# A change to a kernel

A Trainium2 kernel in raw Bass. Each change is traced through the code before it is run; then its result is given, and at the end why.

## The inputs

The reference program's inputs, by name, type and shape:

~~~text
L0_attn_x: float32 [4, 1024, 128]
L0_attn_Wq: float32 [16, 128, 64]
L0_attn_Wk: float32 [16, 128, 64]
L0_attn_Wv: float32 [16, 128, 64]
L0_attn_proj_w: float32 [128, 1024]
L0_attn_proj_b: float32 [128]
L0_ffn_gate_w: float32 [16, 128]
L0_ffn_gate_bias: float32 [16]
L0_ffn_Wg: float32 [16, 64, 128]
L0_ffn_Wu: float32 [16, 64, 128]
L0_ffn_Wd: float32 [16, 128, 64]
L0_ffn_Ws_g: float32 [128, 128]
L0_ffn_Ws_u: float32 [128, 128]
L0_ffn_Ws_d: float32 [128, 128]
L1_attn_norm_w: float32 [128]
L1_attn_skip_w: float32 [256, 128]
L1_attn_in_w: float32 [256, 128]
L1_attn_conv_w: float32 [256, 4]
L1_attn_conv_b: float32 [256]
L1_attn_wd1: float32 [64, 256]
L1_attn_wd2: float32 [256, 64]
L1_attn_wd2_b: float32 [256]
L1_attn_wb: float32 [16, 256]
L1_attn_wc: float32 [16, 256]
L1_attn_A_log: float32 [256, 16]
L1_attn_W_D: float32 [256]
L1_attn_out_w: float32 [128, 256]
L1_ffn_wr: float32 [128, 8]
L1_ffn_br: float32 [8]
L1_ffn_w1: float32 [8, 128, 512]
L1_ffn_b1: float32 [8, 512]
L1_ffn_w2: float32 [8, 512, 128]
L1_ffn_b2: float32 [8, 128]
~~~

## The kernel

This version passes the check below. Parts that the changes do not touch are left out, as marked.

~~~python
from contextlib import ExitStack
import numpy as np
import concourse.bass as bass
from concourse import mybir
ALU = mybir.AluOpType
ACT = mybir.ActivationFunctionType
AX = mybir.AxisListType
F32 = mybir.dt.float32
BF16 = mybir.dt.bfloat16
P = 128
B, S, E = 4, 1024, 128
NTOK = B * S
TILES = NTOK // P
# ... lines 14 to 16 left out
POS = GROUP_TOK * HEADS
PT = POS // P
TT = GROUP_TOK // PT
PAIRS = HEADS // 2
PARTS = 3
MROWS = PARTS * PT
KAUG = HD + MROWS
class Chain:
    def __init__(self, eng, sem, base=0):
        self.eng, self.sem, self.base, self.n = eng, sem, base, 0
    def __call__(self, ins):
        ins.then_inc(self.sem, 1)
        self.n += 1
# ... lines 30 to 35 stand in the diff
    with ExitStack() as ctx:
        sb = lambda n, s, d=F32: ctx.enter_context(nc.sbuf_tensor(f"{tag}_{n}", s, d))
        sem = lambda n: ctx.enter_context(nc.semaphore(f"{tag}_{n}"))
# ... lines 39 to 43 left out
        turned, evicted, weights_loaded = sem("turned"), sem("evicted"), sem("weights_loaded")
        x_loaded = [sem(f"x_loaded{c}") for c in range(LN_CHUNKS)]
        block = ctx.enter_context(nc.Block())
        rounds = 2 if rms_w is not None else 1
        @block.sync
        def _(sp):
            if x_dram is not None:
                for c in range(LN_CHUNKS):
                    sl = slice(c * CT, (c + 1) * CT)
                    sp.dma_start(x[:, sl], x_dram.rearrange("(t p) e -> p t e", p=P)[:, sl]).then_inc(x_loaded[c], 16)
            for dst, src in loads:
                sp.dma_start(dst, src).then_inc(weights_loaded, 16)
            sp.wait_ge(weights_loaded, 16 * len(loads))
        @block.vector
        def _(dve):
            step = Chain(dve, steps)
            for c in range(LN_CHUNKS):
                if x_dram is not None:
                    dve.wait_ge(x_loaded[c], 16)
                if c >= 2:
                    dve.wait_ge(turned, (c - 1) * CT)
# ... lines 65 to 85 left out
        def _(pool):
            for c in range(LN_CHUNKS):
                for r in range(rounds):
                    pool.wait_ge(var_ready, c * rounds + r + 1)
                    sl = slice(c * CT, (c + 1) * CT)
                    pool.tensor_tensor(st[:, 3, sl], st[:, 2, sl], half[:, 0:CT], ALU.pow).then_inc(rstd_ready, 1)
        @block.tensor
        def _(pe):
            for c in range(LN_CHUNKS):
                pe.wait_ge(norm_ready, c + 1)
                for k in range(CT):
                    n = c * CT + k
                    if k % 4 == 0 and n >= 16:
                        pe.wait_ge(evicted, n // 4 - 3)
                    pe.transpose(ps[:, (n // 4) % 4, (k % 4) * P:(k % 4 + 1) * P], xn[:, c % 2, k, :], ident[:]).then_inc(turned, 1)
        @block.scalar
        def _(act):
            if rms_w is not None:
                act.wait_ge(weights_loaded, 16 * len(loads))
            for q in range(TILES // 4):
                act.wait_ge(turned, 4 * q + 4)
                scale = 1.0 if rms_w is None else rms_w[:, 0:1]
                act.activation(xT[:, q * 512:(q + 1) * 512], ps[:, q % 4, :], ACT.Copy if rms_w is None else ACT.Identity, scale=scale).then_inc(evicted, 1)
def attention_block(nc, xT, wq, wk, wv, identb, mask_qk, mask_kq, row_mask, vd, od):
    with ExitStack() as ctx:
        sb = lambda n, s, d=F32: ctx.enter_context(nc.sbuf_tensor(f"at_{n}", s, d))
        sem = lambda n: ctx.enter_context(nc.semaphore(f"at_{n}"))
        pst = lambda n, s, d=F32: ctx.enter_context(nc.psum_tensor(f"at_{n}", s, d))
        xs = sb("xs", [P, P])
        high = sb("high", [P, 2, 2 * PT, PAIRS, TT], BF16)
        low = sb("low", [P, 2, 2 * PT, PAIRS, TT], BF16)
        q1 = sb("q1", [P, 4, PT, P], BF16)
        q2 = sb("q2", [P, 4, PT, P], BF16)
        k1 = sb("k1", [P, 4, PT, P], BF16)
        k2 = sb("k2", [P, 4, PT, P], BF16)
        zeros = sb("zeros", [P, PT, P], BF16)
        vs = sb("vs", [P, HEADS * HD])
        vp = sb("vp", [P, 4, PT, HD + 1])
        rmax = sb("rmax", [P, PT])
        rest = sb("rest", [P, PT])
        mparts = sb("mparts", [P, PARTS, PT], BF16)
        prob = sb("prob", [P, 2, PT * P])
        rden = sb("rden", [P, 4])
        outs = sb("outs", [P, 2, PT, HD])
# ... lines 130 to 143 left out
        score_ps, probs = sem("score_ps"), sem("probs")
        pv_done = sem("pv_done")
        recip, out_ready = sem("recip"), sem("out_ready")
        o_stored = [[sem(f"o_stored{a}{b}") for b in range(2)] for a in range(2)]
        v_stored = sem("v_stored")
        v_loaded = [sem(f"v_loaded{a}") for a in range(2)]
        block = ctx.enter_context(nc.Block())
        FREE = [0, 0, 1, 2, 4, 5, 6, 7]
        ROUNDS = TILES // 2
# ... lines 153 to 173 left out
        def max_pass(pe, slot, g, t):
# ... lines 175 to 178 left out
            pe.wait_ge(tile_max, PT * g + FREE[t])
# ... lines 180 to 192 left out
            pe.transpose(psP[0:MROWS, 0:P // 2].bitcast(BF16), mparts[:].rearrange("p a b -> p (a b)"),
                         identb).then_inc(max_turned, 1)
# ... lines 195 to 201 stand in the diff
                pe.matmul(out, k1[:, slot, j, :], q1[:, slot, t, :], start=j % 4 == 0, stop=False, skip_group_check=True)
                pe.matmul(out, k2[0:KAUG, slot, j, :], q2[0:KAUG, slot, t, :], start=False, stop=j < t,
# ... lines 204 to 210 stand in the diff
                pe.wait_ge(out_ready, 2 * g + t // 4 + 1)
            for j in range(t + 1):
# ... lines 213 to 217 left out
        def _(pe):
# ... lines 219 to 221 left out
            for t in range(PT):
# ... lines 223 to 225 left out
            with pe.Fori(0, ROUNDS) as r:
                for s in range(4):
                    g, tile = 4 * r + s, 2 * r + (s // 2 + 1)
                    for t in range(PT):
# ... lines 230 to 240 left out
                    pv_pass(pe, s, g, 0, PT - 1)
# ... lines 242 to 245 left out
        def pack(dve, slot, tile):
            dve.wait_ge(k_low, tile + 1)
            if not isinstance(tile, int):
                dve.wait_ge(pv_done, 2 * PT * (tile - 1) + 2)
# ... lines 250 to 255 left out
        def reduce_tile(dve, g, t):
            dve.wait_ge(max_ps, PT * g + t + 1)
            dve.tensor_reduce(rmax[:, t:t + 1], psM[:, banks(t):banks(t) + (t + 1) * P], AX.X, ALU.max).then_inc(tile_max, 1)
        def split_max(dve, g):
            dve.wait_ge(tile_max, PT * g + PT)
# ... lines 261 to 270 left out
        def place_max(dve, slot, g):
            dve.wait_ge(max_turned, g + 1)
            src = psP[0:MROWS, 0:P // 2].bitcast(BF16).unsqueeze(1).broadcast_to([MROWS, PT, P])
# ... lines 274 to 280 stand in the diff
            dve.tensor_tensor(outs[:, s % 2, 4 * h:4 * h + 4, :], acc[:, :, 0:HD], bc(rden[:], HD), ALU.mult).then_inc(out_ready, 1)
            dve.wait_ge(out_ready, 2 * g + h + 3)
        @block.vector
        def _(dve):
# ... lines 285 to 288 left out
            for t in range(PT):
# ... lines 290 to 292 left out
            with dve.Fori(0, ROUNDS) as r:
                for s in range(4):
                    g, tile = 4 * r + s, 2 * r + (s // 2 + 1)
                    for t in range(PT):
# ... lines 297 to 306 left out
        def exp_tile(act, g, t):
            act.wait_ge(score_ps, PT * g + t + 1)
            act.wait_ge(pv_done, PT * g + t + 1)
            act.activation(prob[:, t % 2, 0:(t + 1) * P], psS[:, banks(t):banks(t) + (t + 1) * P], ACT.Exp,
                           scale=HD ** -0.5).then_inc(probs, 1)
# ... lines 312 to 323 left out
        def _(act):
            act.activation(xs[:], xT[:, 0:P], ACT.Copy).then_inc(xs_ready, 1)
            upper_part(act, 0, 0)
            upper_part(act, 1, 0)
            v_to_sbuf(act, 0)
            with act.Fori(0, ROUNDS) as r:
                for s in range(4):
                    g, tile = 4 * r + s, 2 * r + (s // 2 + 1)
                    for t in range(PT):
                        exp_tile(act, g, t)
                        if s % 2 == 0 and t in (1, 3):
                            upper_part(act, t // 2, tile)
                        if s % 2 == 0 and t == 5:
                            v_to_sbuf(act, tile)
        def turn_v(sp, slot, tile):
            sp.wait_ge(v_out, tile + 1)
            rows = vd[bass.ds(tile * P, P), :]
            sp.dma_start(rows, vs[:]).then_inc(v_stored, 16)
            sp.wait_ge(v_stored, 16 * tile + 16)
            for h in range(2):
                for t in range(PT):
                    src = vd[bass.ds(tile * P + (h * GROUP_TOK + t * TT), TT), :].rearrange("x (i d) -> i x d", i=HEADS)
                    sp.dma_start(vp[:, slot + h, t, 0:HD], src).then_inc(v_loaded[slot // 2], 16)
        def store_outs(sp, s, g, h):
            sp.wait_ge(out_ready, 2 * g + h + 3)
            for t in range(4 * h, 4 * h + 4):
                dst = od[bass.ds(g * GROUP_TOK + t * TT, TT), :].rearrange("x (i d) -> i x d", i=HEADS)
# ... lines 351 to 356 stand in the diff
                for s in range(4):
                    g, tile = 4 * r + s, 2 * r + (s // 2 + 1)
                    store_outs(sp, s, g, 0)
                    if s % 2 == 0:
                        turn_v(sp, (s + 2) % 4, tile)
# ... lines 362 to 368 stand in the diff
        def _(pool):
            pool.memset(k2[HD:KAUG], 1.0).then_inc(setup, 1)
            pool.wait_ge(setup, 1)
            pool.memset(q2[HD:KAUG], 0.0).then_inc(setup, 1)
            pool.wait_ge(setup, 2)
            pool.memset(zeros[HD:KAUG], 0.0).then_inc(setup, 1)
            pool.wait_ge(setup, 3)
            pool.memset(vp[:, :, :, HD:HD + 1], 1.0).then_inc(setup, 1)
            pool.sem_inc(pv_done, 2)
            pool.sem_inc(out_ready, 2)
            pool.wait_ge(setup, 4)
            pool.sem_inc(rows_clear, 4)
            with pool.Fori(0, ROUNDS) as r:
                for s in range(4):
                    pool.wait_ge(score_ps, PT * (4 * r + s) + PT)
                    pool.tensor_tensor(q2[HD:KAUG, s], zeros[HD:KAUG], zeros[HD:KAUG], ALU.add).then_inc(rows_clear, 1)
                    pool.wait_ge(rows_clear, 4 * r + s + 5)
V_LOADS = 2 * PT * 16
def projection_block(nc, x, wp, bias, od, ident):
    with ExitStack() as ctx:
        sb = lambda n, s, d=F32: ctx.enter_context(nc.sbuf_tensor(f"pr_{n}", s, d))
        sem = lambda n: ctx.enter_context(nc.semaphore(f"pr_{n}"))
# ... lines 391 to 396 left out
        turned, o_turned, y_ps, added, biased = sem("turned"), sem("o_turned"), sem("y_ps"), sem("added"), sem("biased")
        block = ctx.enter_context(nc.Block())
# ... lines 399 to 407 stand in the diff
        @block.tensor
        def _(pe):
            with pe.Fori(0, ROUNDS) as r:
                for s in range(2):
                    pe.wait_ge(loaded[s], 16 * r + 16)
                    for k in range(KC):
                        ins = pe.transpose(psT[:, s, k * P:(k + 1) * P], o[:, s, k, :], ident[:])
# ... lines 415 to 421 stand in the diff
        @block.scalar
# ... lines 423 to 430 stand in the diff
            dve.tensor_tensor(x[:], x[:], bias.unsqueeze(1).broadcast_to([P, TILES, E]), ALU.add).then_inc(biased, 1)
# ... lines 432 to 438 stand in the diff
    sh = list(v.shape)[:-1]
# ... lines 440 to 453 left out
def moe0_block(nc, x, xT, wgate, gbias, lower4, lower16, wg, wu, wd, sel, ident, identb):
    NE, TOPK, SCALE = 16, 4, 2.5
    NP_ = NE // 2
    NC = NP_ + 1
    with ExitStack() as ctx:
        sb = lambda n, s, d=F32: ctx.enter_context(nc.sbuf_tensor(f"m0_{n}", s, d))
        sem = lambda n: ctx.enter_context(nc.semaphore(f"m0_{n}"))
        cwT = sb("cwT", [PARTS * NE, NTOK], BF16)
        with ExitStack() as rc:
# ... lines 463 to 469 left out
            logits, scored, steps, turned, evicted, parts_ready = (rc.enter_context(nc.semaphore(f"r0_{n}")) for n in (
                "logits", "scored", "steps", "turned", "evicted", "parts_ready"))
            block = rc.enter_context(nc.Block())
            @block.tensor
            def _(pe):
                for k in range(TILES):
                    ins = pe.matmul(psL[:, k, :], xT[:, k * P:(k + 1) * P], wgate[:], start=k == 0, stop=k == TILES - 1, skip_group_check=True)
                ins.then_inc(logits, 1)
                pe.wait_ge(parts_ready, 1)
                for k in range(TILES):
                    if k % 8 == 0 and k >= 32:
                        pe.wait_ge(evicted, k // 8 - 3)
                    out = psW[0:PARTS * NE, k // 8, :].bitcast(BF16)[:, (k % 8) * P:(k % 8 + 1) * P]
                    pe.transpose(out, parts[:, k].rearrange("p a b -> p (a b)"), identb).then_inc(turned, 1)
            @block.scalar
            def _(act):
                act.wait_ge(logits, 1)
                act.activation(scores[:], psL[:], ACT.Sigmoid).then_inc(scored, 1)
                for q in range(TILES // 8):
                    act.wait_ge(turned, 8 * q + 8)
                    act.activation(cwT[:, q * 1024:(q + 1) * 1024], psW[0:PARTS * NE, q, :].bitcast(BF16), ACT.Copy).then_inc(evicted, 1)
            @block.vector
            def _(dve):
# ... lines 493 to 519 left out
                dve.sem_inc(parts_ready, 1)
# ... lines 521 to 526 left out
        psT = ctx.enter_context(nc.psum_tensor("m0_psT", [P, TB], F32))
# ... lines 528 to 553 stand in the diff
        @block.scalar
        def _(act):
# ... lines 556 to 565 stand in the diff
            with dve.Fori(0, BLOCKS) as r:
                for c in range(NC):
# ... lines 568 to 584 stand in the diff
def mamba_block(nc, x, xT, skip_w, in_w, conv_w, conv_b, wdbc, wd2, wd2_b, a_log, w_d, out_w, sel32, ident, passed):
    CH, NS, KW, RANK = 2, 16, 4, 64
    PAD = KW - 1
    with ExitStack() as ctx:
        sb = lambda n, s, d=F32: ctx.enter_context(nc.sbuf_tensor(f"mb_{n}", s, d))
        u = sb("u", [P, CH, NTOK])
        gate = sb("gate", [P, CH, NTOK])
        delta = sb("delta", [P, CH, NTOK])
        bcT = sb("bcT", [PARTS * 2 * NS, NTOK], BF16)
        aneg = sb("aneg", [P, CH, NS])
        with ExitStack() as c1:
            sb1 = lambda n, s, d=F32: c1.enter_context(nc.sbuf_tensor(f"mc_{n}", s, d))
            sem = lambda n: c1.enter_context(nc.semaphore(f"mc_{n}"))
            xin = sb1("xin", [P, CH, PAD + S])
            conv = sb1("conv", [P, 2, S])
            ps = c1.enter_context(nc.psum_tensor("mc_ps", [P, 2, CH, TB], F32))
            psi = c1.enter_context(nc.psum_tensor("mc_psi", [P, 2, CH, TB], F32))
# ... lines 602 to 619 stand in the diff
            @block.scalar
            def _(act):
                act.wait_ge(pads, 1)
# ... lines 623 to 636 stand in the diff
            @block.vector
# ... lines 638 to 645 stand in the diff
                            if k == 0:
# ... lines 647 to 650 left out
                            ins.then_inc(conv_ready if k == KW - 1 else taps, 1)
# ... lines 652 to 654 left out
        with ExitStack() as c2:
            sb2 = lambda n, s, d=F32: c2.enter_context(nc.sbuf_tensor(f"md_{n}", s, d))
            sem = lambda n: c2.enter_context(nc.semaphore(f"md_{n}"))
            z1 = sb2("z1", [RANK, 2, TB])
            pos, mag = sb2("pos", [P, 2, CH, TB]), sb2("mag", [P, 2, CH, TB])
            middle, rest = sb2("middle", [2 * NS, TB], BF16), sb2("rest", [2 * NS, TB])
            psA = c2.enter_context(nc.psum_tensor("md_psA", [P, TB], F32))
            psZ = c2.enter_context(nc.psum_tensor("md_psZ", [P, 2, CH, TB], F32))
# ... lines 663 to 680 stand in the diff
            @block.scalar
            def _(act):
                with act.Fori(0, BLOCKS // 2) as r:
# ... lines 684 to 690 stand in the diff
                        act.wait_ge(exp_ready, n + 1)
                        act.activation(mag[:, s], mag[:, s], ACT.Ln, bias=1.0).then_inc(log_ready, 1)
            @block.vector
            def _(dve):
# ... lines 695 to 720 stand in the diff
            sb3 = lambda n, s, d=F32: c3.enter_context(nc.sbuf_tensor(f"ms_{n}", s, d))
            sem = lambda n: c3.enter_context(nc.semaphore(f"ms_{n}"))
            du = sb3("du", [P, CH, S])
            decay, inject, state, part_y = (sb3(n, [P, 2, S]) for n in ("decay", "inject", "state", "part_y"))
            y = sb3("y", [P, CH, S])
            psB = c3.enter_context(nc.psum_tensor("ms_psB", [P, 2, S], F32))
            psC = c3.enter_context(nc.psum_tensor("ms_psC", [P, 2, S], F32))
# ... lines 728 to 739 stand in the diff
                                                bcT[:, bass.ds(b * S + h * TB, TB)], start=True, stop=True)
                        ins.then_inc(bc_ready, 1)
            @block.scalar
            def _(act):
# ... lines 744 to 750 stand in the diff
            @block.vector
            def _(dve):
                with dve.Fori(0, B) as b:
                    seq = bass.ds(b * S, S)
                    base = UNITS * b
                    dve.tensor_tensor(du[:], delta[:, :, seq], u[:, :, seq], ALU.mult).then_inc(du_ready, 1)
                    dve.wait_ge(du_ready, b + 1)
                    for i in range(UNITS + 2):
                        w = i
                        if w < UNITS:
# ... lines 761 to 784 stand in the diff
                    dve.tensor_tensor(u[:, :, seq], y[:], gate[:, :, seq], ALU.mult).then_inc(ends, 1)
                    dve.wait_ge(ends, 3 * b + 3)
            @block.gpsimd
# ... lines 788 to 795 stand in the diff
            yT = c4.enter_context(nc.sbuf_tensor("mo_yT", [P, 2, TB], F32))
            psY = c4.enter_context(nc.psum_tensor("mo_psY", [P, 2, TB], F32))
# ... lines 798 to 814 stand in the diff
            @block.scalar
            def _(act):
# ... lines 817 to 829 stand in the diff
def moe1_block(nc, x, xT, wr, br, lower8, w1, b1, w2, b2, sel8, ident, identb):
    NE, NC = 8, 32
    with ExitStack() as ctx:
        sb = lambda n, s, d=F32: ctx.enter_context(nc.sbuf_tensor(f"m1_{n}", s, d))
        sem = lambda n: ctx.enter_context(nc.semaphore(f"m1_{n}"))
        hotT = sb("hotT", [NE, NTOK], BF16)
        hotF = sb("hotF", [NE, NTOK])
        with ExitStack() as rc:
# ... lines 838 to 841 left out
            logits, steps, turned, evicted, hot_ready = (rc.enter_context(nc.semaphore(f"r1_{n}")) for n in (
                "logits", "steps", "turned", "evicted", "hot_ready"))
            block = rc.enter_context(nc.Block())
            @block.tensor
            def _(pe):
                for k in range(TILES):
                    ins = pe.matmul(psL[:, k, :], xT[:, k * P:(k + 1) * P], wr[:], start=k == 0, stop=k == TILES - 1, skip_group_check=True)
                ins.then_inc(logits, 1)
                pe.wait_ge(hot_ready, 1)
                for k in range(TILES):
                    if k % 4 == 0 and k >= 16:
                        pe.wait_ge(evicted, 2 * (k // 4 - 3))
                    pe.transpose(psW[0:NE, (k // 4) % 4, (k % 4) * P:(k % 4 + 1) * P], v[:, k, :], ident[:]).then_inc(turned, 1)
            @block.scalar
            def _(act):
                for q in range(TILES // 4):
                    act.wait_ge(turned, 4 * q + 4)
                    src = psW[0:NE, q % 4, :]
                    act.activation(hotT[:, q * 512:(q + 1) * 512], src, ACT.Copy).then_inc(evicted, 1)
                    act.activation(hotF[:, q * 512:(q + 1) * 512], src, ACT.Copy).then_inc(evicted, 1)
            @block.vector
            def _(dve):
                step = Chain(dve, steps)
                dve.wait_ge(logits, 1)
                step(dve.tensor_tensor(v[:], psL[:], br.unsqueeze(1).broadcast_to([P, TILES, NE]), ALU.add))
                rank_steps(step, dve, cnt[:], t[:], v[:], NE, lower8)
                step(dve.tensor_scalar(v[:], cnt[:], 0.5, None, ALU.is_lt))
                dve.sem_inc(hot_ready, 1)
# ... lines 870 to 875 left out
        psT = ctx.enter_context(nc.psum_tensor("m1_psT", [P, TB], F32))
# ... lines 877 to 882 stand in the diff
            with pe.Fori(0, BLOCKS) as r:
                sl = bass.ds(r * TB, TB)
# ... lines 885 to 908 stand in the diff
        @block.scalar
        def _(act):
# ... lines 911 to 929 stand in the diff
    with ExitStack() as ctx:
# ... lines 931 to 942 left out
        with nc.Block() as block:
            @block.sync
            def _(sp):
                sp.dma_start(ident[:], a["ident"]).then_inc(const_loaded, 16)
                sp.dma_start(identb[:], a["identb"]).then_inc(const_loaded, 16)
                sp.wait_ge(const_loaded, 32)
            @block.vector
            def _(dve):
                dve.memset(half[:], -0.5).then_inc(const_ready, 1)
                dve.memset(xT[:, NTOK:], 0.0).then_inc(const_ready, 1)
                dve.wait_ge(const_ready, 2)
        def weights(c, names):
            held = {n: c.enter_context(nc.sbuf_tensor(f"w_{n}", list(a[n].shape), a[n].dtype))[:] for n in names}
# ... lines 956 to 976 left out
        with nc.Block() as block:
            @block.sync
            def _(sp):
# ... lines 980 to 987 stand in the diff
    c["mask_qk"], c["mask_kq"] = mask, np.ascontiguousarray(mask.T)
    rows = np.zeros((MROWS, PT, P), np.float32)
    for r in range(MROWS):
        rows[r, r % PT] = 1
    c["row_mask"] = rows.astype(bf16)
    for n in (4, 8, 16):
        c[f"lower{n}"] = np.tile(np.arange(n - 1, -1, -1, dtype=np.float32), (P, 1))
    sel = np.zeros((3, 16, 8, P), np.float32)
# ... lines 996 to 998 left out
    sel = np.zeros((8, 8, P), np.float32)
# ... lines 1000 to 1002 left out
    sel = np.zeros((3, 32, 32, P), np.float32)
# ... lines 1004 to 1007 left out
def host_weights(d):
    ca = np.ascontiguousarray
    pair = lambda w: ca(np.stack([np.concatenate([w[j], w[j + PAIRS]], 1) for j in range(PAIRS)], 1))
    w = {"wq": pair(d["L0_attn_Wq"]), "wk": pair(d["L0_attn_Wk"]),
         "wv": ca(d["L0_attn_Wv"].transpose(1, 0, 2).reshape(E, HEADS * HD)),
         "wp": ca(d["L0_attn_proj_w"].T.reshape(8, P, E).transpose(1, 0, 2)),
         "bp": ca(np.broadcast_to(d["L0_attn_proj_b"], (P, E)))}
    w["wgate"] = ca(d["L0_ffn_gate_w"].T)
    w["gbias"] = ca(np.broadcast_to(d["L0_ffn_gate_bias"], (P, 16)))
    up = lambda we, ws: ca(np.concatenate([we.reshape(1024, E), ws]).reshape(9, P, E).transpose(2, 0, 1))
    w["wg"], w["wu"] = up(d["L0_ffn_Wg"], d["L0_ffn_Ws_g"]), up(d["L0_ffn_Wu"], d["L0_ffn_Ws_u"])
    w["wd"] = ca(np.concatenate([d["L0_ffn_Wd"].transpose(0, 2, 1).reshape(1024, E), d["L0_ffn_Ws_d"].T]).reshape(9, P, E).transpose(1, 0, 2))
# ... lines 1020 to 1023 left out
    w["wdbc"] = chan(np.concatenate([d["L1_attn_wd1"], d["L1_attn_wb"], d["L1_attn_wc"]]).T)
# ... lines 1025 to 1027 left out
    w["wr"], w["br"] = ca(d["L1_ffn_wr"]), ca(np.broadcast_to(d["L1_ffn_br"], (P, 8)))
# ... lines 1029 to 1033 left out
def kernel(**inputs):
    import concourse.bacc as bacc
    from concourse.bass_utils import run_bass_kernel_spmd
    data = {n: np.asarray(v) for n, v in inputs.items()}
    arrays = {**host_constants(), **host_weights(data)}
    arrays["L0_attn_x"] = np.ascontiguousarray(data["L0_attn_x"].reshape(NTOK, E))
    nc = bacc.Bacc("TRN2", target_bir_lowering=False, num_devices=1)
    arrays = {f"in_{n}": v for n, v in arrays.items()}
    aps = {n[3:]: nc.dram_tensor(n, v.shape, mybir.dt.from_np(v.dtype), kind="ExternalInput").ap() for n, v in arrays.items()}
# ... lines 1043 to 1046 left out
~~~

## The check

Each version is built for the chip and then run in the instruction-level simulator with its race detector on. The run must end, and the outputs must be finite and agree with the reference within bounds. A version can fail by a data race, a semaphore race, a deadlock, NaN or inf, wrong values, a read of memory that it has not written, or a refusal by the build. The simulator fills memory that was never written with NaN and refuses most reads of bytes that still belong to an earlier tile.

## Change 1, to the kernel above

~~~diff
--- before.py
+++ after.py
@@ -30,6 +30,9 @@
         self.eng.wait_ge(self.sem, self.base + self.n)
 def bc(ap, n):
     return ap.unsqueeze(len(ap.shape)).broadcast_to([*ap.shape, n])
+def start_at_one(sp, *sems):
+    for s in sems:
+        sp.sem_inc(s, 1)
 LN_CHUNKS = 4
 CT = TILES // LN_CHUNKS
 def layernorm_block(nc, tag, x, xT, half, ident, keep_norm, loads, x_dram=None, rms_w=None):
@@ -195,7 +198,7 @@
         def score_pass(pe, slot, g, t):
             if t == 0:
                 pe.wait_ge(max_rows, g + 1)
-            pe.wait_ge(probs, PT * g + FREE[t])
+            pe.wait_ge(probs, PT * g + FREE[t] + 1)
             for j in range(t + 1):
                 c = banks(t) + j * P
                 out = psS[:, c:c + P]
@@ -204,7 +207,7 @@
                           skip_group_check=True)
             pe.matmul(out, identb, mask_kq, start=False, stop=True, skip_group_check=True).then_inc(score_ps, 1)
         def pv_pass(pe, slot, g, loads, t):
-            pe.wait_ge(probs, PT * g + t + 1)
+            pe.wait_ge(probs, PT * g + t + 2)
             if t == 0:
                 pe.wait_ge(v_loaded[slot // 2], loads)
             if t % 4 == 0:
@@ -274,7 +277,7 @@
             dve.tensor_tensor(q2[HD:KAUG, slot], src, row_mask, ALU.mult).then_inc(max_rows, 1)
         def normalise(dve, s, g, uses, h):
             dve.wait_ge(pv_done, PT * g + 4 * h + 6)
-            dve.wait_ge(o_stored[s % 2][h], 64 * uses)
+            dve.wait_ge(o_stored[s % 2][h], 64 * uses + 1)
             acc = psO[:, h, 0:4 * (HD + 1)].rearrange("p (t c) -> p t c", t=4)
             dve.reciprocal(rden[:], acc[:, :, HD]).then_inc(recip, 1)
             dve.wait_ge(recip, 2 * g + h + 1)
@@ -351,6 +354,7 @@
                 sp.dma_start(dst, outs[:, s % 2, t, :]).then_inc(o_stored[s % 2][h], 16)
         @block.sync
         def _(sp):
+            start_at_one(sp, probs, *o_stored[0], *o_stored[1])
             sp.wait_ge(setup, 4)
             turn_v(sp, 0, 0)
             with sp.Fori(0, ROUNDS) as r:
@@ -362,7 +366,7 @@
                     store_outs(sp, s, g, 1)
             for a in range(2):
                 for b in range(2):
-                    sp.wait_ge(o_stored[a][b], 64 * 2 * ROUNDS)
+                    sp.wait_ge(o_stored[a][b], 64 * 2 * ROUNDS + 1)
             for a in range(2):
                 sp.wait_ge(v_loaded[a], V_LOADS * (ROUNDS + (a == 0)))
         @block.gpsimd
@@ -399,9 +403,10 @@
         ROUNDS = TILES // 2
         @block.sync
         def _(sp):
+            start_at_one(sp, added, turned, y_ps)
             with sp.Fori(0, ROUNDS) as r:
                 for s in range(2):
-                    sp.wait_ge(turned, 2 * r)
+                    sp.wait_ge(turned, 2 * r + 1)
                     sp.dma_start(o[:, s], od[bass.ds((2 * r + s) * P, P), :].rearrange("p (k c) -> p k c", c=P)).then_inc(loaded[s], 16)
             for s in range(2):
                 sp.wait_ge(loaded[s], 16 * ROUNDS)
@@ -415,7 +420,7 @@
                     ins.then_inc(turned, 1)
                 for s in range(2):
                     pe.wait_ge(o_turned, 2 * r + s + 1)
-                    pe.wait_ge(added, 2 * r)
+                    pe.wait_ge(added, 2 * r + 1)
                     for k in range(KC):
                         ins = pe.matmul(psY[:, s, 0:E], oT[:, s, k, :], wp[:, k, :], start=k == 0, stop=k == KC - 1)
                     ins.then_inc(y_ps, 1)
@@ -423,8 +428,8 @@
         def _(act):
             with act.Fori(0, ROUNDS) as r:
                 for s in range(2):
-                    act.wait_ge(turned, 2 * r + s + 1)
-                    act.wait_ge(y_ps, 2 * r)
+                    act.wait_ge(turned, 2 * r + s + 2)
+                    act.wait_ge(y_ps, 2 * r + 1)
                     act.activation(oT[:, s], psT[:, s, :], ACT.Copy).then_inc(o_turned, 1)
         @block.vector
         def _(dve):
@@ -432,7 +437,7 @@
             dve.wait_ge(biased, 1)
             with dve.Fori(0, ROUNDS) as r:
                 for s in range(2):
-                    dve.wait_ge(y_ps, 2 * r + s + 1)
+                    dve.wait_ge(y_ps, 2 * r + s + 2)
                     xt = x[:, bass.ds(2 * r + s, 1), :]
                     dve.tensor_tensor(xt, xt, psY[:, s:s + 1, 0:E], ALU.add).then_inc(added, 1)
 def rank_steps(step, dve, cnt, t, v, n, lower):
@@ -528,26 +533,29 @@
         up_ps, silu_ready, prod_ready, hid_ready, y_ps, y_out, y_turned, added = (sem(n) for n in (
             "up_ps", "silu_ready", "prod_ready", "hid_ready", "y_ps", "y_out", "y_turned", "added"))
         block = ctx.enter_context(nc.Block())
+        @block.sync
+        def _(sp):
+            start_at_one(sp, added, hid_ready, prod_ready, y_out, y_ps, y_turned)
         @block.tensor
         def _(pe):
             with pe.Fori(0, BLOCKS) as r:
                 tok = xT[:, bass.ds(r * TB, TB)]
                 for c in range(NC + 1):
                     if c < NC:
-                        pe.wait_ge(hid_ready, NC * r + c - 1) if c else pe.wait_ge(hid_ready, NC * r)
+                        pe.wait_ge(hid_ready, NC * r + c) if c else pe.wait_ge(hid_ready, NC * r + 1)
                         pe.matmul(psG[:, c % 2, :], wg[:, c, :], tok, start=True, stop=True)
                         ins = pe.matmul(psU[:, c % 2, :], wu[:, c, :], tok, start=True, stop=True)
                         if c < NP_:
                             ins = pe.matmul(psC[:, c % 2, :], sel[:, c, :], cwT[:, bass.ds(r * TB, TB)], start=True, stop=True)
                         ins.then_inc(up_ps, 1)
                     if c == 0:
-                        pe.wait_ge(y_out, r)
+                        pe.wait_ge(y_out, r + 1)
                     else:
-                        pe.wait_ge(hid_ready, NC * r + c)
+                        pe.wait_ge(hid_ready, NC * r + c + 1)
                         ins = pe.matmul(psY[:], wd[:, c - 1, :], hid[:, (c - 1) % 2, :], start=c == 1, stop=c == NC)
                         ins.then_inc(y_ps, 1)
-                pe.wait_ge(y_out, r + 1)
-                pe.wait_ge(added, r)
+                pe.wait_ge(y_out, r + 2)
+                pe.wait_ge(added, r + 1)
                 for k in range(BT):
                     ins = pe.transpose(psT[:, k * P:(k + 1) * P], yT[:, 0, k * P:(k + 1) * P], ident[:])
                 ins.then_inc(y_turned, 1)
@@ -556,10 +564,10 @@
             with act.Fori(0, BLOCKS) as r:
                 for c in range(NC):
                     act.wait_ge(up_ps, NC * r + c + 1)
-                    act.wait_ge(prod_ready, NC * r + c - 1) if c else act.wait_ge(prod_ready, NC * r)
+                    act.wait_ge(prod_ready, NC * r + c) if c else act.wait_ge(prod_ready, NC * r + 1)
                     act.activation(act_s[:, c % 2, :], psG[:, c % 2, :], ACT.Silu).then_inc(silu_ready, 1)
-                act.wait_ge(y_ps, NC * r + NC)
-                act.wait_ge(y_turned, r)
+                act.wait_ge(y_ps, NC * r + NC + 1)
+                act.wait_ge(y_turned, r + 1)
                 act.activation(yT[:, 0, :], psY[:], ACT.Copy).then_inc(y_out, 1)
         @block.vector
         def _(dve):
@@ -568,17 +576,17 @@
                     n = NC * r + c
                     dve.wait_ge(silu_ready, n + 1)
                     if c < NP_:
-                        dve.wait_ge(hid_ready, n)
+                        dve.wait_ge(hid_ready, n + 1)
                         dve.tensor_tensor(prod[:], act_s[:, c % 2, :], psU[:, c % 2, :], ALU.mult).then_inc(prod_ready, 1)
-                        dve.wait_ge(prod_ready, n + 1)
-                        dve.wait_ge(y_ps, n - 1) if c else dve.wait_ge(y_ps, n)
+                        dve.wait_ge(prod_ready, n + 2)
+                        dve.wait_ge(y_ps, n) if c else dve.wait_ge(y_ps, n + 1)
                         dve.tensor_tensor(hid[:, c % 2, :], prod[:], psC[:, c % 2, :], ALU.mult).then_inc(hid_ready, 1)
                     else:
-                        dve.wait_ge(y_ps, n - 1)
+                        dve.wait_ge(y_ps, n)
                         dve.tensor_tensor(hid[:, c % 2, :], act_s[:, c % 2, :], psU[:, c % 2, :], ALU.mult).then_inc(hid_ready, 1)
-                        dve.wait_ge(hid_ready, n + 1)
+                        dve.wait_ge(hid_ready, n + 2)
                         dve.sem_inc(prod_ready, 1)
-                dve.wait_ge(y_turned, r + 1)
+                dve.wait_ge(y_turned, r + 2)
                 xt = x[:, bass.ds(BT * r, BT), :]
                 dve.tensor_tensor(xt, xt, psT[:].rearrange("p (t e) -> p t e", e=E), ALU.add).then_inc(added, 1)
 MAMBA = ["skip_w", "in_w", "conv_w", "conv_b", "wdbc", "wd2", "wd2_b", "a_log", "w_d", "out_w", "sel32", "ident"]
@@ -602,18 +610,21 @@
             pads, skip_ps, gate_ready, in_ps, in_ready, taps, conv_ready, u_ready, a_exp = (sem(n) for n in (
                 "pads", "skip_ps", "gate_ready", "in_ps", "in_ready", "taps", "conv_ready", "u_ready", "a_exp"))
             block = c1.enter_context(nc.Block())
+            @block.sync
+            def _(sp):
+                start_at_one(sp, conv_ready, gate_ready, in_ready, u_ready)
             @block.tensor
             def _(pe):
                 with pe.Fori(0, B) as b:
                     for h in range(2):
                         tok = xT[:, bass.ds(b * S + h * TB, TB)]
-                        pe.wait_ge(in_ready, 2 * b)
+                        pe.wait_ge(in_ready, 2 * b + 1)
                         for c in range(CH):
                             ins = pe.matmul(psi[:, h, c, :], in_w[:, c * P:(c + 1) * P], tok, start=True, stop=True)
                         ins.then_inc(in_ps, 1)
                     for h in range(2):
                         tok = xT[:, bass.ds(b * S + h * TB, TB)]
-                        pe.wait_ge(gate_ready, 2 * b)
+                        pe.wait_ge(gate_ready, 2 * b + 1)
                         for c in range(CH):
                             ins = pe.matmul(ps[:, h, c, :], skip_w[:, c * P:(c + 1) * P], tok, start=True, stop=True)
                         ins.then_inc(skip_ps, 1)
@@ -623,14 +634,14 @@
                 with act.Fori(0, B) as b:
                     for h in range(2):
                         act.wait_ge(in_ps, 2 * b + h + 1)
-                        act.wait_ge(conv_ready, 2 * b)
+                        act.wait_ge(conv_ready, 2 * b + 1)
                         act.activation(xin[:, :, PAD + h * TB:PAD + (h + 1) * TB], psi[:, h], ACT.Copy).then_inc(in_ready, 1)
                     for h in range(2):
                         act.wait_ge(skip_ps, 2 * b + h + 1)
                         act.sem_inc(passed, 1)
                         act.activation(gate[:, :, bass.ds(b * S + h * TB, TB)], ps[:, h], ACT.Silu).then_inc(gate_ready, 1)
                     for c in range(CH):
-                        act.wait_ge(conv_ready, 2 * b + c + 1)
+                        act.wait_ge(conv_ready, 2 * b + c + 2)
                         act.sem_inc(passed, 1)
                         act.activation(u[:, c, bass.ds(b * S, S)], conv[:, c, :], ACT.Silu, bias=conv_b[:, c, 0:1]).then_inc(u_ready, 1)
                 act.activation(aneg[:], a_log, ACT.Exp).then_inc(a_exp, 1)
@@ -638,8 +649,8 @@
             def _(dve):
                 dve.memset(xin[:, :, 0:PAD], 0.0).then_inc(pads, 1)
                 with dve.Fori(0, B) as b:
-                    dve.wait_ge(in_ready, 2 * b + 2)
-                    dve.wait_ge(u_ready, 2 * b)
+                    dve.wait_ge(in_ready, 2 * b + 3)
+                    dve.wait_ge(u_ready, 2 * b + 1)
                     for k in range(KW):
                         for c in range(CH):
                             src, w, out = xin[:, c, k:k + S], conv_w[:, c, k:k + 1], conv[:, c, :]
@@ -663,18 +674,21 @@
             z1_ps, z1_ready, bc_steps, z2_ps, mag_ready, pos_ready, exp_ready, log_ready, delta_ready = (sem(n) for n in (
                 "z1_ps", "z1_ready", "bc_steps", "z2_ps", "mag_ready", "pos_ready", "exp_ready", "log_ready", "delta_ready"))
             block = c2.enter_context(nc.Block())
+            @block.sync
+            def _(sp):
+                start_at_one(sp, bc_steps, delta_ready, pos_ready, z1_ready, z2_ps)
             @block.tensor
             def _(pe):
                 with pe.Fori(0, BLOCKS // 2) as r:
                     for s in range(2):
                         n = 2 * r + s
-                        pe.wait_ge(z1_ready, n)
-                        pe.wait_ge(bc_steps, 4 * n)
+                        pe.wait_ge(z1_ready, n + 1)
+                        pe.wait_ge(bc_steps, 4 * n + 1)
                         for c in range(CH):
                             ins = pe.matmul(psA[0:RANK + 2 * NS, :], wdbc[:, c, :], u[:, c, bass.ds(n * TB, TB)], start=c == 0, stop=c == CH - 1)
                         ins.then_inc(z1_ps, 1)
-                        pe.wait_ge(z1_ready, n + 1)
-                        pe.wait_ge(pos_ready, 2 * r)
+                        pe.wait_ge(z1_ready, n + 2)
+                        pe.wait_ge(pos_ready, 2 * r + 1)
                         for c in range(CH):
                             ins = pe.matmul(psZ[:, s, c, :], wd2[:, c * P:(c + 1) * P], z1[:, s, :], start=True, stop=True)
                         ins.then_inc(z2_ps, 1)
@@ -684,7 +698,7 @@
                     for s in range(2):
                         n = 2 * r + s
                         act.wait_ge(z1_ps, n + 1)
-                        act.wait_ge(z2_ps, 2 * r)
+                        act.wait_ge(z2_ps, 2 * r + 1)
                         act.activation(z1[:, s, :], psA[0:RANK, :], ACT.Copy).then_inc(z1_ready, 1)
                         act.wait_ge(mag_ready, n + 1)
                         act.activation(mag[:, s], mag[:, s], ACT.Exp, scale=-1.0).then_inc(exp_ready, 1)
@@ -695,26 +709,26 @@
                 with dve.Fori(0, BLOCKS // 2) as r:
                     for s in range(2):
                         n = 2 * r + s
-                        dve.wait_ge(z2_ps, n + 1)
+                        dve.wait_ge(z2_ps, n + 2)
                         for c in range(CH):
-                            dve.wait_ge(delta_ready, 2 * r)
+                            dve.wait_ge(delta_ready, 2 * r + 1)
                             dve.tensor_scalar(mag[:, s, c, :], psZ[:, s, c, :], wd2_b[:, c, 0:1], 0.0, ALU.add, ALU.min)
                         for c in range(CH):
                             ins = dve.tensor_scalar(pos[:, s, c, :], psZ[:, s, c, :], wd2_b[:, c, 0:1], 0.0, ALU.add, ALU.max)
                         ins.then_inc(pos_ready, 1)
-                        dve.wait_ge(pos_ready, n + 1)
+                        dve.wait_ge(pos_ready, n + 2)
                         dve.tensor_tensor(mag[:, s], pos[:, s], mag[:, s], ALU.subtract).then_inc(mag_ready, 1)
                         dve.wait_ge(z1_ps, n + 1)
                         part = [bcT[k * 2 * NS:(k + 1) * 2 * NS, bass.ds(n * TB, TB)] for k in range(PARTS)]
                         dve.tensor_copy(part[0], psA[RANK:RANK + 2 * NS, :]).then_inc(bc_steps, 1)
-                        dve.wait_ge(bc_steps, 4 * n + 1)
+                        dve.wait_ge(bc_steps, 4 * n + 2)
                         dve.tensor_tensor(rest[:], psA[RANK:RANK + 2 * NS, :], part[0], ALU.subtract).then_inc(bc_steps, 1)
-                        dve.wait_ge(bc_steps, 4 * n + 2)
+                        dve.wait_ge(bc_steps, 4 * n + 3)
                         dve.tensor_copy(middle[:], rest[:]).then_inc(bc_steps, 1)
-                        dve.wait_ge(bc_steps, 4 * n + 3)
+                        dve.wait_ge(bc_steps, 4 * n + 4)
                         dve.tensor_copy(part[1], middle[:])
                         dve.tensor_tensor(part[2], rest[:], middle[:], ALU.subtract).then_inc(bc_steps, 1)
-                        dve.wait_ge(bc_steps, 4 * n + 4)
+                        dve.wait_ge(bc_steps, 4 * n + 5)
                         dve.wait_ge(log_ready, n + 1)
                         dve.tensor_tensor(delta[:, :, bass.ds(n * TB, TB)], pos[:, s], mag[:, s], ALU.add).then_inc(delta_ready, 1)
         with ExitStack() as c3:
@@ -728,12 +742,15 @@
             bc_ready, du_ready, decay_ready, inject_ready, state_ready, read_out, summed, ends = (sem(n) for n in (
                 "bc_ready", "du_ready", "decay_ready", "inject_ready", "state_ready", "read_out", "summed", "ends"))
             block = c3.enter_context(nc.Block())
+            @block.sync
+            def _(sp):
+                start_at_one(sp, read_out, state_ready, summed)
             UNITS = CH * NS
             @block.tensor
             def _(pe):
                 with pe.Fori(0, B) as b:
                     for n in range(NS):
-                        pe.wait_ge(read_out, UNITS * b + max(0, CH * (n - 1)))
+                        pe.wait_ge(read_out, UNITS * b + max(0, CH * (n - 1)) + 1)
                         for bank, row in ((psB, n), (psC, NS + n)):
                             for h in range(2):
                                 ins = pe.matmul(bank[:, n % 2, h * TB:(h + 1) * TB], sel32[:, row, :],
@@ -744,7 +761,7 @@
                 with act.Fori(0, B) as b:
                     for w in range(UNITS):
                         n, c = w // CH, w % CH
-                        act.wait_ge(state_ready, UNITS * b + max(0, w - 1))
+                        act.wait_ge(state_ready, UNITS * b + max(0, w - 1) + 1)
                         act.sem_inc(passed, 1)
                         act.activation(decay[:, w % 2, :], delta[:, c, bass.ds(b * S, S)], ACT.Exp,
                                        scale=aneg[:, c, n:n + 1]).then_inc(decay_ready, 1)
@@ -761,24 +778,24 @@
                             n, c = w // CH, w % CH
                             if c == 0:
                                 dve.wait_ge(bc_ready, NS * b + n + 1)
-                            dve.wait_ge(state_ready, base + max(0, w - 1))
+                            dve.wait_ge(state_ready, base + max(0, w - 1) + 1)
                             dve.tensor_tensor(inject[:, w % 2, :], du[:, c, :], psB[:, n % 2, :], ALU.mult).then_inc(inject_ready, 1)
                         w = i - 1
                         if 0 <= w < UNITS:
                             dve.wait_ge(inject_ready, base + w + 1)
                             dve.wait_ge(decay_ready, base + w + 1)
-                            dve.wait_ge(read_out, base + max(0, w - 1))
+                            dve.wait_ge(read_out, base + max(0, w - 1) + 1)
                             dve.tensor_tensor_scan(state[:, w % 2, :], decay[:, w % 2, :], inject[:, w % 2, :], 0.0,
                                                    ALU.mult, ALU.add).then_inc(state_ready, 1)
                         w = i - 2
                         if 0 <= w:
                             n, c = w // CH, w % CH
-                            dve.wait_ge(state_ready, base + w + 1)
+                            dve.wait_ge(state_ready, base + w + 2)
                             if n:
-                                dve.wait_ge(summed, (UNITS - CH) * b + max(0, w - CH - 1))
+                                dve.wait_ge(summed, (UNITS - CH) * b + max(0, w - CH - 1) + 1)
                             out = part_y[:, w % 2, :] if n else y[:, c, :]
                             dve.tensor_tensor(out, state[:, w % 2, :], psC[:, n % 2, :], ALU.mult).then_inc(read_out, 1)
-                    dve.wait_ge(summed, (UNITS - CH) * b + UNITS - CH)
+                    dve.wait_ge(summed, (UNITS - CH) * b + UNITS - CH + 1)
                     for c in range(CH):
                         dve.scalar_tensor_tensor(y[:, c, :], u[:, c, seq], w_d[:, c, 0:1], y[:, c, :], ALU.mult, ALU.add).then_inc(ends, 1)
                     dve.wait_ge(ends, 3 * b + 2)
@@ -788,8 +805,8 @@
             def _(pool):
                 with pool.Fori(0, B) as b:
                     for w in range(CH, UNITS):
-                        pool.wait_ge(read_out, UNITS * b + w + 1)
-                        pool.wait_ge(summed, (UNITS - CH) * b + max(0, w - CH - 1))
+                        pool.wait_ge(read_out, UNITS * b + w + 2)
+                        pool.wait_ge(summed, (UNITS - CH) * b + max(0, w - CH - 1) + 1)
                         pool.tensor_tensor(y[:, w % CH, :], y[:, w % CH, :], part_y[:, w % 2, :], ALU.add).then_inc(summed, 1)
         with ExitStack() as c4:
             sem = lambda n: c4.enter_context(nc.semaphore(f"mo_{n}"))
@@ -798,17 +815,20 @@
             psT = c4.enter_context(nc.psum_tensor("mo_psT", [P, 2, TB], F32))
             y_ps, y_out, y_turned, added = (sem(n) for n in ("y_ps", "y_out", "y_turned", "added"))
             block = c4.enter_context(nc.Block())
+            @block.sync
+            def _(sp):
+                start_at_one(sp, added, y_out, y_turned)
             @block.tensor
             def _(pe):
                 with pe.Fori(0, BLOCKS // 2) as r:
                     for s in range(2):
-                        pe.wait_ge(y_out, 2 * r)
+                        pe.wait_ge(y_out, 2 * r + 1)
                         for c in range(CH):
                             ins = pe.matmul(psY[:, s, :], out_w[:, c, :], u[:, c, bass.ds((2 * r + s) * TB, TB)], start=c == 0, stop=c == CH - 1)
                         ins.then_inc(y_ps, 1)
                     for s in range(2):
-                        pe.wait_ge(y_out, 2 * r + s + 1)
-                        pe.wait_ge(added, 2 * r)
+                        pe.wait_ge(y_out, 2 * r + s + 2)
+                        pe.wait_ge(added, 2 * r + 1)
                         for k in range(BT):
                             ins = pe.transpose(psT[:, s, k * P:(k + 1) * P], yT[:, s, k * P:(k + 1) * P], ident[:])
                         ins.then_inc(y_turned, 1)
@@ -817,13 +837,13 @@
                 with act.Fori(0, BLOCKS // 2) as r:
                     for s in range(2):
                         act.wait_ge(y_ps, 2 * r + s + 1)
-                        act.wait_ge(y_turned, 2 * r)
+                        act.wait_ge(y_turned, 2 * r + 1)
                         act.activation(yT[:, s, :], psY[:, s, :], ACT.Copy).then_inc(y_out, 1)
             @block.vector
             def _(dve):
                 with dve.Fori(0, BLOCKS // 2) as r:
                     for s in range(2):
-                        dve.wait_ge(y_turned, 2 * r + s + 1)
+                        dve.wait_ge(y_turned, 2 * r + s + 2)
                         xt = x[:, bass.ds(BT * (2 * r + s), BT), :]
                         dve.tensor_tensor(xt, xt, psT[:, s, :].rearrange("p (t e) -> p t e", e=E), ALU.add).then_inc(added, 1)
 MOE1 = ["wr", "br", "lower8", "w1", "b1", "w2", "b2", "sel8", "ident", "identb"]
@@ -877,6 +897,9 @@
         h_ps, gelu_ready, hid_ready, y_ps, y_out, y_turned, added = (sem(n) for n in (
             "h_ps", "gelu_ready", "hid_ready", "y_ps", "y_out", "y_turned", "added"))
         block = ctx.enter_context(nc.Block())
+        @block.sync
+        def _(sp):
+            start_at_one(sp, added, gelu_ready, hid_ready, y_out, y_ps, y_turned)
         LAG = 2
         @block.tensor
         def _(pe):
@@ -885,24 +908,24 @@
                 for i in range(NC + LAG):
                     c = i
                     if c < NC:
-                        pe.wait_ge(gelu_ready, NC * r + max(0, c - 1))
+                        pe.wait_ge(gelu_ready, NC * r + max(0, c - 1) + 1)
                         if c % 4 == 0:
-                            pe.wait_ge(hid_ready, NC * r + max(0, c - 4))
+                            pe.wait_ge(hid_ready, NC * r + max(0, c - 4) + 1)
                         ins = pe.matmul(psH[:, c % 2, :], w1[:, c * P:(c + 1) * P], xT[:, sl], start=True, stop=True)
                         if c % 4 == 0:
                             ins = pe.matmul(psC[:, (c // 4) % 2, :], sel8[:, c // 4, :], hotT[:, sl], start=True, stop=True)
                         ins.then_inc(h_ps, 1)
                     c = i - LAG
                     if c == 0:
-                        pe.wait_ge(y_out, r)
+                        pe.wait_ge(y_out, r + 1)
                     if c >= 0:
-                        pe.wait_ge(hid_ready, NC * r + c + 1)
+                        pe.wait_ge(hid_ready, NC * r + c + 2)
                         ins = pe.matmul(psY[:], w2[:, c, :], hid[:, c % 2, :], start=c == 0, stop=c == NC - 1)
                         ins.then_inc(y_ps, 1)
                     if c == 0:
                         pe.matmul(psY[:], b2[:], hotF[:, sl], start=False, stop=False)
-                pe.wait_ge(y_out, r + 1)
-                pe.wait_ge(added, r)
+                pe.wait_ge(y_out, r + 2)
+                pe.wait_ge(added, r + 1)
                 for k in range(BT):
                     ins = pe.transpose(psT[:, k * P:(k + 1) * P], yT[:, k * P:(k + 1) * P], ident[:])
                 ins.then_inc(y_turned, 1)
@@ -911,19 +934,19 @@
             with act.Fori(0, BLOCKS) as r:
                 for c in range(NC):
                     act.wait_ge(h_ps, NC * r + c + 1)
-                    act.wait_ge(hid_ready, NC * r + max(0, c - 2))
+                    act.wait_ge(hid_ready, NC * r + max(0, c - 2) + 1)
                     act.activation(g[:, c % 3, :], psH[:, c % 2, :], ACT.Gelu, bias=b1[:, c:c + 1]).then_inc(gelu_ready, 1)
-                act.wait_ge(y_ps, NC * r + NC)
-                act.wait_ge(y_turned, r)
+                act.wait_ge(y_ps, NC * r + NC + 1)
+                act.wait_ge(y_turned, r + 1)
                 act.activation(yT[:], psY[:], ACT.Copy).then_inc(y_out, 1)
         @block.vector
         def _(dve):
             with dve.Fori(0, BLOCKS) as r:
                 for c in range(NC):
-                    dve.wait_ge(gelu_ready, NC * r + c + 1)
-                    dve.wait_ge(y_ps, NC * r + max(0, c - 1))
+                    dve.wait_ge(gelu_ready, NC * r + c + 2)
+                    dve.wait_ge(y_ps, NC * r + max(0, c - 1) + 1)
                     dve.tensor_tensor(hid[:, c % 2, :], g[:, c % 3, :], psC[:, (c // 4) % 2, :], ALU.mult).then_inc(hid_ready, 1)
-                dve.wait_ge(y_turned, r + 1)
+                dve.wait_ge(y_turned, r + 2)
                 xt = x[:, bass.ds(BT * r, BT), :]
                 dve.tensor_tensor(xt, xt, psT[:].rearrange("p (t e) -> p t e", e=E), ALU.add).then_inc(added, 1)
 def four_layers(nc, a, out):
@@ -980,8 +1003,7 @@
                 sp.dma_start(out.rearrange("(t p) e -> p t e", p=P), x[:]).then_inc(stored, 16)
                 sp.wait_ge(stored, 16)
 def host_constants():
-    import ml_dtypes
-    bf16 = ml_dtypes.bfloat16
+    bf16 = np.dtype("bfloat16")
     c = {"ident": np.eye(P, dtype=np.float32), "identb": np.eye(P, dtype=np.float32).astype(bf16)}
     at = np.arange(P) % TT * HEADS + np.arange(P) // TT
     mask = np.where(at[None, :] <= at[:, None], 0.0, -1e30).astype(bf16)
~~~

### Trace

1. Hunks in order.
- A new helper `start_at_one` has SP add 1 to each named semaphore.
- Attention: targets on `probs` and `o_stored[a][b]` rise by one, in `score_pass`, `pv_pass`, `normalise` and SP's closing waits. SP starts with the helper.
- Projection: `added`, `turned`, `y_ps`.
- moe0: a new sync body, with `added, hid_ready, prod_ready, y_out, y_ps, y_turned`.
- Mamba c1: `conv_ready, gate_ready, in_ready, u_ready`. c2: `bc_steps, delta_ready, pos_ready, z1_ready, z2_ps`. c3: `read_out, state_ready, summed`. c4: `added, y_out, y_turned`.
- moe1: `added, gelu_ready, hid_ready, y_out, y_ps, y_turned`.
- Host: `bf16 = np.dtype("bfloat16")` replaces the `ml_dtypes` import.
- No buffer, bank, shape or index moves.

2. Two questions apply to each semaphore. Does every wait gain exactly one? Is SP's increment ordered before the engine's first increment? If it is not, a wait for n+1 could be met either by SP plus n, or by n+1 without SP.

3. Attention `probs`. ACT increments it in `exp_tile` after `score_ps >= PT*g+t+1`. PE's first `score_ps` follows `pe.wait_ge(probs, 0 + FREE[0] + 1)`, a wait for 1. Nothing but SP can supply that 1, because ACT's first exp needs the score. At g=0, t=2 the target is 1+1=2: SP plus exp 0. At t=7 it is 8: SP plus exps 0 to 6, as before. `pv_pass` at t=0 waits for 2, exp 0 done. At g=63, t=7 it waits for 504+9=513, and the total is 1+512=513, so it is reachable.

4. Attention `o_stored`. Its 16s come from `sp.dma_start(...)` in `store_outs`, issued after SP's own `sem_inc`, and also after `out_ready >= 2g+h+3`. DVE adds that after `wait_ge(o_stored, 64*uses+1)`. If the first use has `uses` 0, the target is 1, which only SP meets. The next target is 65 = 1 + 4 stores of 16. A partial set of four gives at most 64 with SP's 1, so 65 means all four landed. At the end, 64*2*16+1 = 2049 is the exact total.

5. Is a DMA semaphore that starts at 1 legal? The Trainium skill's DMA page, in its rules for kernel authors, says such a semaphore should be dedicated, be 0 at first DMA use and be waited on at multiples of 16. This version departs from all three. The count arithmetic in step 4 still holds, since each DMA adds a full 16 and the 1 precedes them. Whether the builder or simulator enforces the rule is not shown. This stays open as a risk.

6. Projection. SP itself waits `turned >= 2*r+1`, 1 at r=0, met by its own increment. It then loads. PE's first `turned` follows `loaded[s] >= 16`, and that DMA is issued after all three of SP's increments, so `turned`, `added` and `y_ps` are all ordered. ACT at r=0, s=0 waits `turned >= 2`: SP plus one transpose group. DVE waits `y_ps >= 2`: one projection. At r=15, s=1 it is 33 = 1+32. PE's `added >= 2r+1` keeps the old meaning.

7. moe0, r=0. PE waits `hid_ready >= 1` before any `up_ps`. ACT waits `prod_ready >= 1` before Silu. DVE waits for Silu, so SP's `hid_ready` and `prod_ready` precede DVE's own. For `y_ps`, DVE at c=0 waits `n+1 = 1` before writing `hid`, and PE's first `y_ps` needs `hid_ready >= 2`. PE waits `y_out >= 1` at c=0, before the `y_ps` that ACT needs. ACT waits `y_turned >= 1` before `y_out`, and PE turns after `y_out >= 2`. PE waits `added >= 1` before turning, and DVE adds after `y_turned >= 2`. All six are gated.
 Middle trip, c=4, n=4: `y_ps >= 4` is SP plus three, so `hid` slot 0, read by the third matmul (chunk 2), is free. At c=8, `y_ps >= 8` means chunk 6 is read. ACT at the end waits 9r+10 = all nine. `prod_ready` at the end of a block is 9r+10, and the next block's c=0 waits 9(r+1)+1, equal to it.

8. Mamba c1, b=0. PE waits `in_ready >= 1`, and ACT increments it only after `in_ps`. PE waits `gate_ready >= 1` before `skip_ps`. ACT waits `conv_ready >= 1` before filling `xin`, and DVE convolves only after `in_ready >= 3`, both halves. DVE waits `u_ready >= 1`, and ACT's `u` needs `conv_ready >= 2`. At b=3 DVE waits `in_ready >= 9` = 1+8. Lines 647-650 and 652-654 are left out, and any wait there on these names is not visible.

9. Mamba c2, n=0. `z1_ready >= 1` and `bc_steps >= 1` stand before `z1_ps`, which both ACT's and DVE's increments need. `z2_ps >= 1` stands before ACT's z1, and PE's z2 needs `z1_ready >= 2`. `pos_ready >= 1` precedes z2. DVE waits `delta_ready >= 1` before its own increment. The bc chain 2, 3, 4, 5 matches 1 plus each step; next n waits 4+1=5, all four.

10. Mamba c3. PE waits `read_out >= 1` before `bc_ready`; DVE's products need that. DVE waits `state_ready >= 1` before the inject ahead of its first scan. The Pool's first sum waits `summed >= 1`. Middle, b=1, w=10: the read needs `summed >= 30+7+1` = 38, seven sums this trip (w=2 to 8), so `part_y` slot 0 of w=8 is free. The Pool waits `read_out >= 32+12` = 44, SP plus 43, so read 10 is done. The end wait 30b+31 equals the total after that trip.

11. Mamba c4 and moe1. In c4, PE waits `y_out >= 1`, ACT waits `y_turned >= 1` before its `y_out`, and PE waits `added >= 1` before turning. In moe1, PE waits `gelu_ready >= 1` and `hid_ready >= 1` before `h_ps`; DVE waits `y_ps >= 1` before `hid`; PE at i=2 waits `y_out >= 1`; ACT and PE gate `y_turned` and `added` as in step 7. At c=31 DVE waits `y_ps >= 32r+31`, chunk 29 read, slot 1 free. PE's last hid target 32r+33 is the total.

12. Could a new sync body act before the block opens? SP's increments sit inside each `nc.Block()`, as `layernorm_block` already has SP start its DMAs at once. The allocation and clearing of semaphores between scopes is not printed. `start_at_one` touches only names that its own scope created.

13. Host name. `np.dtype("bfloat16")` resolves only once `ml_dtypes` has registered the type. The file no longer imports it, but `concourse` and its `mybir.dt.from_np` handle bf16 arrays and are imported at the top, so registration is likely, though unprinted. The values are the same.

14. Weighing. No printed wait on a raised semaphore was left at its old target, and each SP increment precedes the first engine increment through a wait for 1. The riskiest access is DVE's rewrite of `outs` under the mixed `o_stored`; `dve.wait_ge(o_stored[s % 2][h], 64 * uses + 1)` closes it. The residual doubts are the DMA semaphore rule of step 5 and the dtype name. The forecast is a pass.

Verdict before the run: it passes the check (chance of passing: 82 in 100).

### Result

The version passed the check.

## Why change 1 passed

A near version failed with a data race:

~~~text
PsumBankConflict: PSUM bank conflict (core 0): PE WRITE(ms_psC) and the earlier DVE READ(ms_psC) both use PSUM bank 4, partitions 0-31, and nothing orders them: the earlier instruction is DVE instruction #2062 and engine PE is only synchronized with DVE instructions through #2059.
Prior Instruction I-4422 : DVE TensorTensor wait:S[ms_state_ready]>=R[DVE_tmp_4413] out=[dt.float32@ms_y_set+1024:[[2048, 128], [1, 1024]]] in=[dt.float32@ms_state_set+1024:[[2048, 128], [1, 1024]], dt.float32@ms_psC_set:[[2048, 128], [1, 1024]]] op=AluOpType.mult  update:S[ms_read_out]++1
[cut]
~~~

From that version to this one:

~~~diff
--- before.py
+++ after.py
@@ -751,5 +751,5 @@
                 with pe.Fori(0, B) as b:
                     for n in range(NS):
-                        pe.wait_ge(read_out, UNITS * b + max(0, CH * (n - 1)))
+                        pe.wait_ge(read_out, UNITS * b + max(0, CH * (n - 1)) + 1)
                         for bank, row in ((psB, n), (psC, NS + n)):
                             for h in range(2):
~~~

The wait most easily left too low is PE's reuse of the two `psB`/`psC` slots. In the Mamba scan SP now adds 1 to `read_out`, so every target on it must rise by one.

With `pe.wait_ge(read_out, UNITS * b + max(0, CH * (n - 1)) + 1)`, PE at b=0, n=2 waits for 2*1+1 = 3: SP's 1 plus DVE's reads w=0 and w=1. Those are the two reads of slot 0 for n=0, so the slot is free to overwrite.

The near version lacks that `+ 1`. At n=2 it waits for 2, which SP plus read w=0 meet. Read w=1 may still be running. The message shows this: the DVE read has `out=[dt.float32@ms_y_set+1024`, which is `y[:, 1, :]`, and its input is `ms_psC` slot 0, so n=0, c=1, w=1. PE was synchronized only through DVE #2059, and the read is #2062. That the PE write is the n=2 matmul is likely; the message does not print it.

The code gives the count. The PSUM skill page gives the rule that two engines must not touch one bank and quadrant at once. It says the hardware raises an error and does not stall, and that colliding reads mostly return wrong data. The near version on a chip: not run.

The trace in hindsight. The forecast was right. The general claim in step 14, that no printed wait on a raised semaphore kept its old target, decided it, and a recount agrees. But step 10 checked PE's `read_out` wait only at its first value, 1. It never worked n=2, where the target 3 protects slot 0, and step 14 named `outs` as the riskiest access instead.

The pass settles for this checker that `o_stored` starting at 1 and `np.dtype("bfloat16")` are accepted. It does not settle the DMA page's rule of 0 at first DMA use on a chip: not run. Step 8 left waits in omitted lines open; step 12 left semaphore clearing between scopes open, and step 13 guessed that the dtype is registered.

To carry over. When a semaphore is given a starting count, recount every wait on it at the first trip that reuses a buffer, not only at its first value: a target left one low lets the last reader of the slot be overtaken.
